# A change to a kernel

A Trainium2 kernel in raw Bass. Each change is traced through the code before it is run; then its result is given, and at the end why.

## The inputs

The reference program's inputs, by name, type and shape:

~~~text
L0_attn_x: float32 [32, 256, 128]
L0_attn_wq: float32 [128, 1024]
L0_attn_wk_down: float32 [128, 64]
L0_attn_wv_down: float32 [128, 64]
L0_attn_wk_up: float32 [32, 128]
L0_attn_wv_up: float32 [32, 128]
L0_attn_wo: float32 [1024, 128]
L0_ffn_switch_w: float32 [128, 8]
L0_ffn_switch_b: float32 [8]
L0_ffn_w1: float32 [8, 128, 512]
L0_ffn_b1: float32 [8, 512]
L0_ffn_w2: float32 [8, 512, 128]
L0_ffn_b2: float32 [8, 128]
L1_attn_w_qkv: float32 [384, 128]
L1_attn_w_out: float32 [128, 128]
L1_attn_b_out: float32 [128]
L1_ffn_w_gate: int32 [384, 128]
L1_ffn_w_up: int32 [384, 128]
L1_ffn_w_down: int32 [128, 384]
L2_attn_ln_gamma: float32 [128]
L2_attn_ln_beta: float32 [128]
L2_attn_W_in: float32 [128, 512]
L2_attn_b_in: float32 [512]
L2_attn_conv_w: float32 [256, 3]
L2_attn_conv_b: float32 [256]
L2_attn_W_delta: float32 [256, 256]
L2_attn_b_delta: float32 [256]
L2_attn_W_out: float32 [256, 128]
L2_attn_b_out: float32 [128]
L2_ffn_W1: float32 [8, 512, 128]
L2_ffn_b1: float32 [8, 512]
L2_ffn_W2: float32 [8, 128, 512]
L2_ffn_b2: float32 [8, 128]
L3_attn_w_in: float32 [256, 128]
L3_attn_b_in: float32 [256]
L3_attn_w_a: float32 [128, 1, 32]
L3_attn_b_a: float32 [128]
L3_attn_w_b: float32 [128, 1, 32]
L3_attn_b_b: float32 [128]
L3_attn_w_out: float32 [128, 256]
L3_attn_b_out: float32 [128]
L3_ffn_wqkv: float32 [2, 128, 1536]
L3_ffn_q_scale: float32 [2, 64]
L3_ffn_k_scale: float32 [2, 64]
L3_ffn_wo: float32 [2, 512, 128]
L3_ffn_ln_g: float32 [2, 128]
L3_ffn_ln_b: float32 [2, 128]
L3_ffn_w1: float32 [2, 128, 682]
L3_ffn_b1: float32 [2, 682]
L3_ffn_w2: float32 [2, 341, 128]
L3_ffn_b2: float32 [2, 128]
~~~

## The kernel

This version passes the check below. Parts that the changes do not touch are left out, as marked.

~~~python
import itertools
from contextlib import ExitStack
from dataclasses import dataclass
import numpy as np
import concourse.bass as bass
from concourse import mybir
F32 = mybir.dt.float32
I32 = mybir.dt.int32
U32 = mybir.dt.uint32
BF16 = mybir.dt.bfloat16
ALU = mybir.AluOpType
ACT = mybir.ActivationFunctionType
AX = mybir.AxisListType
P = 128
B, T = 32, 256
N = B * T
C = 512
ROUNDS = N // (2 * C)
PAIRS = B // 2
EPS = 1e-5
NEG = -3.0e38
PRIME = 64
HEADS, N_KV, LAT = 8, 2, 32
EXPERTS, FF0 = 8, 512
FT0 = FF0 // P
TOK = N // P
TILES = -(-(TOK + EXPERTS - 1) // 8) * 8
HD1, HID1 = 8, 384
INNER, TAPS2, GROUPS, INTER = 256, 3, 8, 512
# ... lines 30 to 32 left out
BLK = 32
class Step:
    def __init__(self, sem, by):
        self.sem, self.by, self.base, self.per = sem, by, by * PRIME, 0
        self.inc = (sem, by)
    def at(self, i, n=0):
        first = self.base + (n + 1) * self.by
        return (self.sem, i * (self.per * self.by) + first)
class Stage:
    def __init__(self, rounds, early=(), **per):
        self.rounds, self.early, self.per = rounds, early, per
    def __enter__(self):
        for name, per in self.per.items():
            STEPS[name].per = per
            STEPS[name].base += (name in self.early) * per * STEPS[name].by
    def __exit__(self, *_):
        for name, per in self.per.items():
            STEPS[name].base += self.rounds * per * STEPS[name].by
            STEPS[name].per = 0
STEPS = {}
NUMBER = []
COMPUTE = [
# ... lines 55 to 59 left out
    "a4", "g1", "g2", "g3", "g4", "g5", "t_add", "first",
    "spread", "spread_sb", "q_ps", "q_sb", "k_ps", "k_sb", "v_ps", "v_sb", "o_ps", "o_sb",
    "v_mixed", "rawmax", "qt_ps", "qt_sb", "kt_ps", "kt_sb", "ot_ps", "ot_sb",
    "value_ps", "high_ps", "padded", "tapped", "convolved", "value", "gate_ps", "gate", "delta_ps", "tanh", "delta", "b_scan", "swept", "both", "fused", "gelu",
# ... lines 64 to 66 left out
MOVES = ["loaded", "stored", "fetched0", "fetched1", "fetched2", "stored0", "stored1"]
POOL_MOVES = ["moved0", "moved1"]
X_MOVES = [f"x{k}" for k in range(8)]
def cols(i, u, width, parts=2):
    return bass.ds(i * (parts * width) + u * width, width)
def build(nc, a, out):
    ctx = ExitStack()
    with ctx:
        def keep(name, shape, dt=F32):
            return ctx.enter_context(nc.sbuf_tensor(name, shape, dt))
        STEPS.clear()
        NUMBER.clear()
        for n in COMPUTE:
            STEPS[n] = Step(ctx.enter_context(nc.semaphore(n)), 1)
        for n in MOVES:
            STEPS[n] = Step(ctx.enter_context(nc.semaphore(n)), 16)
        for n in X_MOVES:
            STEPS[n] = Step(ctx.enter_context(nc.semaphore(n)), 16)
            STEPS[n].base = 0
        for n in POOL_MOVES:
            STEPS[n] = Step(ctx.enter_context(nc.semaphore(n)), 16)
            STEPS[n].base = 0
        m = {
            "x": keep("x_res", [P, N]),
            "xn": keep("xn", [P, N + T]),
            "s": keep("s_branch", [P, N]),
            "ident": keep("ident", [P, P]),
            "mean": keep("mean_matrix", [P, P]),
# ... lines 95 to 97 left out
            "half": keep("minus_half", [P, 16]),
        }
        ps = ctx.enter_context(nc.psum_tensor("banks", [P, 8, C], F32))
        start(nc, m, a)
        first_layer(nc, ps, m, a)
        area = keep("weights", [P, AREA])
        lin, lin_pairs = linear_weights(area, a)
        scan, norm, scan_pairs = scan_weights(area, a)
        with ExitStack() as mem:
            raw = on_chip(nc, mem)("raw", P, 3, HID1, dt=I32)
            layer_norm(nc, ps, m, m["x"], m["xn"], ahead=lin_pairs)
# ... lines 109 to 119 stand in the diff
                gelu, gelu_pairs = gelu_weights(nc, mem, a, layer)
                local_attention(nc, ps, m, local[layer][0], gelu_pairs, gelu,
                                local[layer + 1][1] if layer + 1 < DEPTH else [], out if layer == DEPTH - 1 else None)
def on_chip(nc, mem):
    NUMBER.append(len(NUMBER))
    return lambda name, *shape, dt=F32: mem.enter_context(nc.sbuf_tensor(f"{name}_{NUMBER[-1]}", list(shape), dt))
def carve(area, *shapes):
    views, at = [], 0
    for shape in shapes:
        size = int(np.prod(shape))
# ... lines 130 to 134 left out
def fetch(sp, pairs):
    S = STEPS
    for dst, src in pairs:
        sp.dma_start(dst, src).then_inc(S["loaded"].sem, 16)
    sp.wait_ge(S["loaded"].sem, S["loaded"].base + 16 * len(pairs))
# ... lines 140 to 146 left out
def start(nc, m, a):
    S = STEPS
    with nc.Block() as block:
        @block.sync
        def _(sp):
            for k in range(8):
                at = slice(k * (N // 8), (k + 1) * (N // 8))
                sp.dma_start(m["x"][:, at], a["x"][:, at]).then_inc(S[f"x{k}"].sem, 16)
            for step in [step for step in S.values() if step.base]:
                sp.sem_inc(step.sem, step.base)
        @block.gpsimd
        def _(pool):
            pool.memset(m["ident"][:], 0.0).then_inc(S["g1"].sem, 1)
            pool.memset(m["mean"][:], 1.0 / P)
            pool.memset(m["xn"][:, N:], 0.0)
            pool.memset(m["eps"][:], EPS)
            pool.memset(m["half"][:], -0.5)
            pool.memset(m["causal"][:], 0.0)
            pool.memset(m["band"][:], 0.0).then_inc(S["g1"].sem, 1)
            pool.wait_ge(S["g1"].sem, PRIME + 2)
            pool.affine_select(out=m["ident"][:], in_=m["ident"][:], compare_op=ALU.not_equal, fill=1.0,
                               base=0, pattern=[[-1, P]], channel_multiplier=1)
            for qb in range(2):
                pool.affine_select(out=m["causal"][:, qb, :], in_=m["causal"][:, qb, :], compare_op=ALU.is_ge,
                                   fill=NEG, base=qb * P, pattern=[[-1, T]], channel_multiplier=1)
                last = pool.affine_select(out=m["band"][:, qb, :], in_=m["band"][:, qb, :], compare_op=ALU.is_ge,
                                          fill=NEG, base=qb * P, pattern=[[-1, T]], channel_multiplier=1)
            last.then_inc(S["g1"].sem, 1)
            pool.wait_ge(S["g1"].sem, PRIME + 3)
# ... lines 176 to 181 left out
def layer_norm(nc, ps, m, src, dst, ahead=(), clear=()):
    S, W = STEPS, 4
    R = N // (W * C)
    with ExitStack() as mem:
        buf = on_chip(nc, mem)
# ... lines 187 to 189 left out
        with Stage(R, mean=W, centered=W, squared=W, variance=W, logged=W, deviation=W, normed=W), nc.Block() as block:
            @block.gpsimd
            def _(pool):
                for part in clear:
                    pool.memset(part, 0.0).then_inc(S["g5"].sem, 1)
            @block.sync
            def _(sp):
                if clear:
                    sp.wait_ge(S["g5"].sem, S["g5"].base + len(clear))
                if ahead:
                    fetch(sp, ahead)
            @block.tensor
            def _(pe):
                for i in range(R):
                    for u in range(W):
                        pe.wait_ge(*S["centered"].at(i, u - W))
                        pe.matmul(ps[:, u, :], m["mean"][:], source(i, u), start=True, stop=True)\
                            .then_inc(*S["mean"].inc)
                    for u in range(W):
                        pe.wait_ge(*S["squared"].at(i, u))
                        pe.wait_ge(*S["logged"].at(i, u - W))
                        pe.matmul(ps[:, W + u, :], m["mean"][:], sq[:, u], start=True, stop=True)\
                            .then_inc(*S["variance"].inc)
# ... lines 213 to 228 left out
            def _(dve):
                for i in range(R):
                    for u in range(W):
                        dve.wait_ge(*S["mean"].at(i, u))
                        dve.wait_ge(*S["normed"].at(i, u - W))
                        dve.tensor_tensor(xc[:, u], source(i, u), ps[:, u, :], ALU.subtract)\
                            .then_inc(*S["centered"].inc)
                    for u in range(W):
                        dve.wait_ge(*S["deviation"].at(i, u))
                        dve.tensor_tensor(dst[:, cols(i, u, C, W)], xc[:, u], sd[:, u], ALU.mult).then_inc(*S["normed"].inc)
# ... lines 239 to 243 left out
def shift_in(pool, dst, src, i, u, width, free, parts=2, first=None):
    S = STEPS
    seqs = width // T
    pool.wait_ge(*free)
    pool.wait_ge(S["first"].sem, PRIME)
    for b in range(seqs):
        at = (i * (parts * width) + u * width if first is None else first) + b * T
        pool.tensor_copy(dst[0:64, b, :], src[0:64, bass.ds(at, T)])
        last = pool.tensor_copy(dst[64:128, b, 1:T], src[64:128, bass.ds(at, T - 1)])
# ... lines 253 to 262 left out
def first_layer(nc, ps, m, a):
    with ExitStack() as mem:
        buf = on_chip(nc, mem)
# ... lines 266 to 271 left out
        with ExitStack() as early:
            up_w, bias2 = on_chip(nc, early)("w1b1", P, EXPERTS, FF0 + FT0), on_chip(nc, early)("b2", P, EXPERTS, P)
            late = m["s"][:, N // 2:].rearrange("p (e f) -> p e f", e=EXPERTS)
            with ExitStack() as rows_mem:
                rows = on_chip(nc, rows_mem)("token_rows", P, TOK, P)
                first_norm(nc, ps, m, a, r, w, rows, sorted_x)
                route(nc, ps, r)
                weights = [(up_w[:, e, 0:FF0], a["L0_ffn_w1"][e]) for e in range(EXPERTS)] \
# ... lines 280 to 295 left out
    S, R = STEPS, ROUNDS * 2
    with ExitStack() as mem:
        buf = on_chip(nc, mem)
        xc, sq, sd = buf("ln_xc", P, 4, C), buf("ln_sq", P, 4, C), buf("ln_sd", P, 2, C)
        both, sb, zeros = buf("ident_switch", P, P + EXPERTS), buf("switch_b", P, EXPERTS), buf("zero_rows", P, 8, P)
# ... lines 301 to 303 left out
        early_in = (S["loaded"].sem, S["loaded"].base + 16 * len(early))
# ... lines 305 to 307 left out
        def tokens(c):
            return slice(c * C, (c + 1) * C)
        def tile_bank(c, k):
            return 4 + 2 * (c % 2) + k // 2, (k % 2) * (P + EXPERTS)
        with Stage(R, mean=1, centered=1, squared=1, variance=1, logged=1, deviation=1, normed=1, turned=1, turned_sb=1,
                   v1=1), nc.Block() as block:
            @block.gpsimd
            def _(pool):
                pool.tensor_copy(both[:, 0:P], m["ident"][:])
                pool.memset(zeros[:], 0.0).then_inc(S["g5"].sem, 1)
            @block.sync
            def _(sp):
                for dst, src in early:
                    sp.dma_start(dst, src).then_inc(S["loaded"].sem, 16)
                sp.wait_ge(*early_in)
                for dst, src in later:
                    sp.dma_start(dst, src).then_inc(S["loaded"].sem, 16)
                sp.wait_ge(S["g5"].sem, S["g5"].base + 1)
                for k in range(TILES // 8 + 1):
                    sp.dma_start(tile_rows(sorted_x, 8 * k, 8), zeros[:]).then_inc(S["loaded"].sem, 16)
                sp.wait_ge(S["loaded"].sem, S["loaded"].base + 16 * (len(early) + len(later) + TILES // 8 + 1))
            @block.tensor
            def _(pe):
                pe.wait_ge(S["g5"].sem, S["g5"].base + 1)
# ... lines 332 to 390 left out
                        dve.tensor_tensor(m["xn"][:, tokens(c - 2)], xc[:, (c - 2) % 4], sd[:, c % 2], ALU.mult)\
# ... lines 392 to 394 left out
        with Stage(1, prep=1, prep_sb=1), nc.Block() as block:
            @block.tensor
            def _(pe):
                for h in range(HEADS):
                    pe.matmul(ps[:, 0, h * LAT:(h + 1) * LAT], wqt[:, h], wkut[:], start=True, stop=True)
                for h in range(HEADS):
                    mm = pe.matmul(ps[32 * (h % 4):32 * (h % 4) + 32, 1, (h // 4) * P:(h // 4 + 1) * P], wvut[:],
                                   wo[:, h], start=True, stop=True)
                mm.then_inc(*S["prep"].inc)
            @block.vector
            def _(dve):
                low, high, causal = slice(0, 64), slice(64, P), m["causal"]
                dve.tensor_scalar(w["hide"][low, 0], causal[low, 0, 0:P], -1e30, None, ALU.max)
                dve.tensor_scalar(w["hide"][low, 1], causal[low, 1, 64:64 + P], -1e30, None, ALU.max)
                dve.tensor_scalar(w["hide"][high, 0], causal[high, 0, 64:64 + P], -1e30, None, ALU.max)
                dve.tensor_scalar(w["hide"][high, 1], causal[high, 0, 0:P], -1e30, None, ALU.max)
                dve.tensor_copy(w["one"][:], m["ident"][:])
                for c in range(2):
                    dve.tensor_copy(w["wk"][:, c], wkd[:, c * LAT:(c + 1) * LAT].unsqueeze(1).to_broadcast([P, 4, LAT]))
                dve.wait_ge(*S["prep"].at(0, 0))
                dve.tensor_scalar(w["wq"][:].rearrange("p c l -> p (c l)"), ps[:, 0, 0:2 * P], float(P) ** -0.5, None,
                                  ALU.mult)
                dve.tensor_copy(w["wv"][:], bank(ps, 1, 2, P)).then_inc(*S["prep_sb"].inc)
def latent_attention(nc, ps, m, w, first_pair, pairs, move, weights):
    S = STEPS
    W = 3 * P
    with ExitStack() as mem:
        buf = on_chip(nc, mem)
# ... lines 423 to 426 left out
        sums, rs = buf("row_sums", P, 2, 2, HEADS), buf("inv_sums", P, 2, HEADS)
# ... lines 428 to 538 left out
                            pool.tensor_copy(xf[:, u], m["xn"][:, at:at + T]).then_inc(*S["copied"].inc)
# ... lines 540 to 547 left out
            def _(sp):
                for dst, src in weights:
                    sp.dma_start(dst, src).then_inc(S["loaded"].sem, 16)
                sp.wait_ge(S["loaded"].sem, S["loaded"].base + 16 * len(weights))
# ... lines 552 to 589 left out
                                act.wait_ge(S["first"].sem, PRIME)
# ... lines 591 to 629 left out
def route(nc, ps, r):
    S = STEPS
    E = EXPERTS
    with ExitStack() as mem:
        buf = on_chip(nc, mem)
# ... lines 635 to 637 left out
        before, ones = buf("before", P, P), buf("ones", P, E * TOK)
        mx, oh, ex, big = buf("top", P, TOK), buf("chosen", P, TOK, E), buf("ex", P, TOK, E), buf("first_top", P, TOK)
        cnt, cum, pos = buf("count", P, E, TOK), buf("cum_count", P, E, TOK), buf("pos", P, E, TOK)
        ends, tiles, rows, adj = buf("row_ends", P, E + 1), buf("tile_ends", P, E + 1), buf("rows", P, E), buf("adj", P, E)
# ... lines 642 to 645 left out
        with Stage(1, v1=25, a1=1, m1=1), nc.Block() as block:
            @block.gpsimd
            def _(pool):
                pool.iota(ints[:, 0:E], pattern=[[-1, E]], base=E, channel_multiplier=0)
                pool.iota(ints[:, E:E + TOK], pattern=[[P, TOK]], base=0, channel_multiplier=0)
                pool.iota(ints[:, E + TOK:], pattern=[[1, TILES + 8]], base=0, channel_multiplier=0)
                pool.memset(before[:], 1.0)
                pool.memset(ends[:], 0.0)
                pool.memset(tiles[:], 0.0)
                pool.memset(ones[:], 1.0).then_inc(S["g5"].sem, 1)
                pool.wait_ge(S["g5"].sem, S["g5"].base + 1)
                pool.tensor_copy(nums[:], ints[:])
                pool.affine_select(out=before[:], in_=before[:], compare_op=ALU.is_ge, fill=0.0, base=-1,
                                   pattern=[[1, P]], channel_multiplier=-1).then_inc(S["g5"].sem, 1)
            @block.tensor
            def _(pe):
                pe.wait_ge(S["g5"].sem, S["g5"].base + 2)
                pe.wait_ge(*S["v1"].at(0, 4))
                flat = oh[:].rearrange("p k e -> p (k e)")
                pe.matmul(ps[:, 2, :], before[:], flat, start=True, stop=True)
                pe.matmul(ps[:, 3, :], ones[:, 0:P], flat, start=True, stop=True).then_inc(*S["m1"].inc)
            @block.scalar
            def _(act):
                act.wait_ge(*S["v1"].at(0, 1))
                act.activation(ex[:], lg[:], ACT.Exp).then_inc(*S["a1"].inc)
            @block.vector
            def _(dve):
                dve.wait_ge(S["g5"].sem, S["g5"].base + 2)
# ... lines 674 to 733 left out
    S = STEPS
    G, LAG = TILES // 4, 2
    with ExitStack() as mem:
        buf = on_chip(nc, mem)
        xs, xt, ys = buf("rows_in", P, 3, 4, P), buf("rows_turned", P, 2, C), buf("rows_out", P, 2, 4, P)
        w1, w2, hs = buf("w1b1_now", P, 2, FF0 + FT0), buf("w2b2_now", P, 4, FF0 + P), buf("hidden", P, 4, FT0, P)
        with Stage(1, turned=G, copied=G, up=TILES, gated=TILES, act_a=TILES, down=TILES, added=TILES, g1=TILES, g2=TILES,
                   fetched0=G // 3, fetched1=G // 3, fetched2=G // 3, stored0=G // 2, stored1=G // 2), nc.Block() as block:
            @block.sync
            def _(sp):
                def fetch(g):
                    sp.dma_start(xs[:, g % 3], tile_rows(sorted_x, 4 * g, 4)).then_inc(*S[f"fetched{g % 3}"].inc)
                for g in range(3):
                    fetch(g)
                for g in range(G):
                    sp.wait_ge(*S["added"].at(0, 4 * g + 3))
                    sp.dma_start(tile_rows(sorted_y, 4 * g, 4), ys[:, g % 2]).then_inc(*S[f"stored{g % 2}"].inc)
                    if g + 3 < G:
                        sp.wait_ge(*S["turned"].at(0, g))
                        fetch(g + 3)
                for u in range(2):
                    sp.wait_ge(*S[f"stored{u}"].at(0, G // 2 - 1))
# ... lines 756 to 786 left out
            def _(pool):
                for n in range(TILES):
                    e = pool.value_load(r["tile"][0:1, n:n + 1], min_val=0, max_val=EXPERTS - 1)
                    pool.wait_ge(*S["added"].at(0, n - 4))
                    pool.tensor_copy(w2[:, n % 4, 0:FF0], down_w[:, bass.ds(e, 1), :].rearrange("p a b -> p (a b)"))
                    pool.tensor_copy(w2[:, n % 4, FF0:], bias2[:, bass.ds(e, 1), :].rearrange("p a b -> p (a b)"))\
                        .then_inc(*S["g2"].inc)
# ... lines 794 to 813 left out
                    dve.tensor_copy(xt[:, g % 2], ps[:, 0]).then_inc(*S["copied"].inc)
# ... lines 815 to 832 left out
    S, R = STEPS, ROUNDS * 2
    with ExitStack() as mem:
        gate = on_chip(nc, mem)("gate", P, 2, C)
        with Stage(R, silu=1, turned=1, weighed=1, added=1), nc.Block() as block:
            @block.scalar
            def _(act):
                act.preload_act_table_set("silu_and_others")
                for c in range(R):
                    for k in range(4):
                        t = 4 * c + k
                        last = act.activation(got[:, t], got[:, t], ACT.Silu, scale=r["prob"][:, t:t + 1])
                    last.then_inc(*S["silu"].inc)
            @block.tensor
            def _(pe):
                for c in range(R):
                    pe.wait_ge(*S["silu"].at(c, 0))
                    pe.wait_ge(*S["weighed"].at(c, -4))
                    for k in range(4):
                        mm = pe.transpose(ps[:, c % 4, k * P:(k + 1) * P], got[:, 4 * c + k], m["ident"][:])
                    mm.then_inc(*S["turned"].inc)
            @block.vector
            def _(dve):
                for c in range(R + 1):
                    if c < R:
                        dve.wait_ge(*S["turned"].at(c, 0))
                        dve.wait_ge(*S["added"].at(c, -2))
                        dve.tensor_tensor(gate[:, c % 2], ps[:, c % 4], m["s"][:, c * C:(c + 1) * C], ALU.mult)\
                            .then_inc(*S["weighed"].inc)
                    if c >= 1:
                        x = m["x"][:, (c - 1) * C:c * C]
                        dve.wait_ge(*S["weighed"].at(c, -1))
                        dve.tensor_tensor(x, x, gate[:, (c - 1) % 2], ALU.add).then_inc(*S["added"].inc)
# ... lines 865 to 867 left out
def linear_attention(nc, ps, m, weights, ahead):
    S, R = STEPS, 2 * ROUNDS
    KV_AT, Q_AT, HEADS_AT, DEN_AT, OUT_AT = 0, 2, 3, 5, 6
    with ExitStack() as mem:
        buf = on_chip(nc, mem)
        wq, wout, bout = weights
# ... lines 874 to 880 left out
        def tokens(c):
            return slice(c * C, (c + 1) * C)
# ... lines 883 to 886 left out
        with Stage(1, kv_ps=R, q_ps=R, k_exp=R, k_relu=R, v_sb=R, q_exp=R, q_relu=R, k_phi=R, q_phi=R, heads_ps=R,
                   k_sum=R, k_heads=R, kv_heads=R, num_ps=R, den_ps=R, den=R, z_inv=R, weighed=R, o_ps=R,
                   o_sb=R), nc.Block() as block:
            @block.gpsimd
            def _(pool):
                pool.memset(va[:], 1.0)
                pool.memset(tiny[:], 1e-6)
                pool.memset(blocks[:], 1.0).then_inc(S["g5"].sem, 1)
                pool.wait_ge(S["g5"].sem, S["g5"].base + 1)
                view = blocks[:].rearrange("p (h d) -> p h d", d=HD1)
                pool.affine_select(out=view, in_=view, compare_op=ALU.is_ge, fill=0.0, base=0,
                                   pattern=[[-HD1, P // HD1], [0, HD1]], channel_multiplier=1)\
                    .then_inc(S["g5"].sem, 1)
                pool.wait_ge(S["g5"].sem, S["g5"].base + 2)
                pool.affine_select(out=view, in_=view, compare_op=ALU.is_ge, fill=0.0, base=HD1 - 1,
                                   pattern=[[HD1, P // HD1], [0, HD1]], channel_multiplier=-1)\
                    .then_inc(S["g5"].sem, 1)
            @block.sync
            def _(sp):
                fetch(sp, ahead)
# ... lines 907 to 959 left out
                act.wait_ge(S["g5"].sem, S["g5"].base + 3)
# ... lines 961 to 1003 left out
                dve.wait_ge(S["g5"].sem, S["g5"].base + 3)
# ... lines 1005 to 1020 left out
                        dve.tensor_tensor(y[:, n % 2], ps[:, num_bank(n)], z[:, n % 2], ALU.mult).then_inc(*S["weighed"].inc)
# ... lines 1022 to 1035 left out
def integer_ffn(nc, ps, m, raw, ahead, gb):
    S, R, W = STEPS, 2 * ROUNDS, 4
    FT = HID1 // P
    OUT_AT, IN_AT, ROWS_AT, BACK_AT = 4, 5, 6, 7
    TAIL = 5
    with ExitStack() as mem:
        buf = on_chip(nc, mem)
        w = buf("w_deq", P, 3, HID1)
        sg, hd, gate = buf("silu_gate", P, 3, C), buf("hid1", P, 3, C), buf("gate", P, 2, C)
        rows, rows2 = buf("ln_rows", P, 3, W, P), buf("ln_rows2", P, 2, W, P)
        st, mv = buf("ln_stats", P, 2, 2, W, 6), buf("ln_moments", P, 2, R, W, 2)
        rs, shift = buf("ln_scale", P, 2, R, W), buf("ln_shift", P, R, W)
        def tokens(c):
            return slice(c * C, (c + 1) * C)
# ... lines 1050 to 1052 left out
        with Stage(1, prep=2, gate_ps=FT * R, up=FT * R, act_a=FT * R, gated=FT * R, down=FT * R, silu=R, weighed=R,
# ... lines 1054 to 1056 left out
            def _(sp):
                fetch(sp, ahead)
# ... lines 1059 to 1133 left out
                            act.wait_ge(S["loaded"].sem, S["loaded"].base + 16 * len(ahead))
# ... lines 1135 to 1158 left out
                    dve.tensor_scalar(rs[:, 0, c], mv[:, 0, c, :, 1], EPS, None, ALU.add).then_inc(*S["m3"].inc)
# ... lines 1160 to 1187 left out
            def _(pool):
                for n in range(R + 1):
                    if n < R:
                        pool.wait_ge(*S["m3"].at(0, n))
                        pool.tensor_tensor(rs[:, 0, n], rs[:, 0, n], m["half"][:, 0:W], ALU.pow).then_inc(*S["deviation"].inc)
                    if n >= 1:
                        c = n - 1
                        pool.wait_ge(*S["rawmax"].at(0, c))
                        pool.tensor_tensor(rs[:, 1, c], rs[:, 1, c], m["half"][:, 0:W], ALU.pow).then_inc(*S["g2"].inc)
                        pool.wait_ge(*S["g2"].at(0, c))
                        pool.wait_ge(*S["turned"].at(0, c - 2))
                        for t in range(W):
                            last = pool.tensor_scalar(rows2[:, c % 2, t], rows[:, c % 3, t], mv[:, 1, c, t, 0:1],
# ... lines 1201 to 1203 left out
def scan_weights(area, a):
# ... lines 1205 to 1207 left out
    win, wdel, wout, bin_, cw, cb, bdel, bout, brow, cwrow, gb = w
# ... lines 1209 to 1216 left out
def scan_mixer(nc, ps, m, weights):
    S, R = STEPS, 2 * ROUNDS
    IT = INNER // P
    E = T + 1
    with ExitStack() as mem:
        buf = on_chip(nc, mem)
        win, wdel, wout, bin_, cw, cb, bdel, bout, brow, cwrow = weights
# ... lines 1224 to 1229 left out
        def tokens(c):
            return slice(c * C, (c + 1) * C)
# ... lines 1232 to 1235 left out
        with Stage(1, prep=3, prep_sb=1, value_ps=R, high_ps=R, padded=R, tapped=R, convolved=R, value=2 * R, gate_ps=2 * R, gate=2 * R, delta_ps=2 * R, tanh=2 * R, delta=2 * R,
                   b_scan=2 * R, swept=2 * R, both=2 * R, fused=2 * R, o_ps=R, added=R), nc.Block() as block:
            @block.tensor
            def _(pe):
# ... lines 1240 to 1252 left out
                def gate(c):
# ... lines 1254 to 1283 left out
            def _(act):
# ... lines 1285 to 1295 left out
                for c in range(R):
# ... lines 1297 to 1302 left out
                    for q in range(IT):
# ... lines 1304 to 1306 left out
                        act.activation(gt[:, c % 2, q], ps[:, 2 + q], ACT.Tanh, bias=half_b[:, 0, q:q + 1], scale=0.5)\
                            .then_inc(*S["gate"].inc)
# ... lines 1309 to 1318 left out
            def _(pool):
                pool.memset(vp[:], 0.0)
                pool.memset(dl[:], 0.0)
                pool.memset(bb[:], 0.0).then_inc(*S["prep_sb"].inc)
                pool.wait_ge(*S["prep_sb"].at(0, 0))
                for c in range(R):
                    for q in range(IT):
                        e = IT * c + q
                        pool.wait_ge(*S["tanh"].at(0, e))
                        pool.wait_ge(*S["swept"].at(0, e - 2 * IT))
                        pool.tensor_scalar(dl[:, c % 2, q, :, 0:T], by_seq(th[:, c % 2, q]), 0.5, 0.5, ALU.mult, ALU.add)\
                            .then_inc(*S["delta"].inc)
            @block.vector
            def _(dve):
                rows = cwrow[:].rearrange("p (e k) -> p k e", k=TAPS2)[:, :, 0:P]
                first, second = m["ident"][:, 0:1], m["ident"][:, 1:2]
# ... lines 1335 to 1338 left out
                dve.scalar_tensor_tensor(minus[:], first, -1.0, second, ALU.mult, ALU.subtract)
                dve.scalar_tensor_tensor(edge[:], rows[:, 1], first, rows[:, 0], ALU.mult, ALU.add)
# ... lines 1341 to 1349 left out
                def out(c):
                    dve.wait_ge(*S["o_ps"].at(0, c))
                    dve.scalar_tensor_tensor(m["s"][:, tokens(c)], ps[:, 6 + c % 2], bout[:, 0:1], m["xn"][:, tokens(c)],
                                             ALU.add, ALU.add).then_inc(*S["added"].inc)
# ... lines 1354 to 1362 left out
                for c in range(R):
# ... lines 1364 to 1378 left out
                            .then_inc(*S["swept"].inc)
                    for q in range(IT):
                        dve.wait_ge(*S["swept"].at(0, IT * c + q))
                        dve.tensor_tensor(sc[:, q, 0, :, 0:T], sc[:, q, 0, :, 0:T], sc[:, q, 1, :, 0:T], ALU.add)\
                            .then_inc(*S["both"].inc)
                    for q in range(IT):
                        dve.wait_ge(*S["both"].at(0, IT * c + q))
                        dve.wait_ge(*S["gate"].at(0, IT * c + q))
                        dve.wait_ge(*S["o_ps"].at(0, c - 2))
# ... lines 1388 to 1461 stand in the diff
    head = carve(area, (HEAD, 2, P))[0]
    rest = buf("toeplitz", P, 2 * BLK - HEAD, 2, P)
    bi, bt, bo = buf("bin3", P, 2), buf("bconv3", P, 2, BLK), buf("bout3", P, 1)
    win, wout = (m["causal"][:, q].rearrange("p (q e) -> p q e", q=2) for q in range(2))
    pairs = [(win, a["L3_attn_w_in"].rearrange("p (q e) -> p q e", q=2)),
             (wout, a["L3_attn_w_out"].rearrange("(q p) h -> p q h", p=P)),
             (bi[:], a["L3_attn_b_in"]), (bo[:], column(a["L3_attn_b_out"]))]
    W = 3 * BLK
    for q, (w, b) in enumerate((("L3_attn_w_a", "L3_attn_b_a"), ("L3_attn_w_b", "L3_attn_b_b"))):
        for j in range(4):
            rows = slice(BLK * j, BLK * j + BLK)
            for before in range(2):
                for part, lo, hi in ((head, 0, HEAD), (rest, HEAD, 2 * BLK)):
                    lo, hi = max(lo, q * BLK), min(hi, (q + 1) * BLK)
                    if lo < hi:
                        first = 0 if part is head else HEAD
                        pairs.append((part[rows, lo - first:hi - first, before, rows],
# ... lines 1479 to 1485 stand in the diff
    R = B // SEQS
    ZS, OUTS = SEQS, SEQS // 2
    CS = C // (SEQS * K)
    SETS = BLK // CS
    with ExitStack() as mem:
        buf = on_chip(nc, mem)
        head, rest, bi, bt, bo, win, wout = weights
        zt = buf("z_blocks", P, 2, BLK, SEQS, K)
        ob = buf("gated_chan", P, 2, 2, C)
# ... lines 1495 to 1498 left out
        def toep(q, ch, before):
            n = q * BLK + ch
            return head[:, n, before] if n < HEAD else rest[:, n - HEAD, before]
        with Stage(R, m1=ZS, a1=ZS, v1=ZS, m2=2 * SETS, v2=2 * SETS, a2=SETS, v3=SETS, v4=OUTS, m3=OUTS, a3=OUTS), \
                nc.Block() as block:
            @block.sync
            def _(sp):
                sp.wait_ge(*S["m2"].at(R - 1, 2 * SETS - 1))
                fetch(sp, ahead)
            @block.tensor
            def _(pe):
                for i in range(R):
                    for z in range(ZS):
                        pe.wait_ge(*S["a1"].at(i, z - 2))
                        pe.matmul(ps[:, z % 2, :], win[:, z % 2], m["xn"][:, bass.ds(i * (SEQS * T) + z // 2 * C, C)],
                                  start=True, stop=True).then_inc(*S["m1"].inc)
                    pe.wait_ge(*S["v1"].at(i, ZS - 1))
                    for n in range(2 * SETS):
# ... lines 1517 to 1523 left out
                        mm.then_inc(*S["m2"].inc)
                    for k in range(OUTS):
                        pe.wait_ge(*S["v4"].at(i, k))
                        pe.wait_ge(*S["a3"].at(i, k - 2))
                        for q in range(2):
                            mm = pe.matmul(ps[:, 6 + k % 2, :], wout[:, q], ob[:, k % 2, q], start=(q == 0), stop=(q == 1))
                        mm.then_inc(*S["m3"].inc)
            @block.scalar
            def _(act):
                act.preload_act_table_set("sigmoid_and_others")
                for i in range(R):
                    for z in range(ZS):
                        act.wait_ge(*S["m1"].at(i, z))
                        act.wait_ge(*S["v1"].at(i, z - 4))
# ... lines 1538 to 1543 left out
                    for k in range(OUTS):
                        act.wait_ge(*S["m3"].at(i, k))
                        act.wait_ge(S["first"].sem, PRIME)
                        act.activation(m["s"][:, bass.ds(i * (SEQS * T) + k * C, C)], ps[:, 6 + k % 2, :],
                                       ACT.Identity, bias=bo[:, 0:1]).then_inc(*S["a3"].inc)
            @block.vector
            def _(dve):
                def add_bias(i, n):
                    dve.wait_ge(*S["m2"].at(i, n))
# ... lines 1553 to 1557 left out
                def gate(i, g):
                    dve.wait_ge(*S["a2"].at(i, g))
                    for q in range(2):
                        last = dve.tensor_tensor(zt[:, q, g * CS:(g + 1) * CS],
# ... lines 1562 to 1564 left out
                    last.then_inc(*S["v3"].inc)
                for i in range(R):
# ... lines 1567 to 1578 left out
                    for k in range(OUTS):
                        dve.wait_ge(*S["m3"].at(i, k - 2))
                        for q in range(2):
                            seqs = zt[:, q, :, 2 * k:2 * k + 2]
                            last = dve.transpose(ob[:, k % 2, q].rearrange("p (b k t) -> p b k t", b=2, k=K),
# ... lines 1584 to 1586 left out
MISC = [("qt_sb", 1), ("added", -3), ("q_sb", 3), ("kt_sb", 1), ("k_sb", 3), ("v_sb", 1), ("ot_sb", -2)]
QT_AT, OUT_AT, Q_AT, KT_AT, K_AT, V_AT, OT_AT = range(7)
# ... lines 1589 to 1593 left out
def local_attention(nc, ps, m, weights, ahead, ffn_weights, after, out):
    S = STEPS
    QW = HEADS * DH
    R = TOK // 4
    with ExitStack() as mem:
# ... lines 1599 to 1603 left out
        st, tw = buf("qk_rot", P, 4, 2 * QW), buf("qk_cross", P, 2, 2 * QW)
# ... lines 1605 to 1609 left out
        sums, rs = buf("row_sums", P, 2, HEADS), buf("inv_sums", P, HEADS)
# ... lines 1611 to 1629 left out
        def pe_free(pe, i, k, j):
            u = len(MISC) * k + j - 2
            while u >= -4 * len(MISC):
                k, j = divmod(u, len(MISC))
                name, ahead = MISC[j]
# ... lines 1635 to 1638 left out
        def pe_scores(pe, i, k):
# ... lines 1640 to 1643 left out
            for par in range(2):
                rows = slice(64 * par, 64 * par + 64)
# ... lines 1646 to 1649 left out
            for c in range(4):
                for par in range(2):
                    rows = slice(64 * par, 64 * par + 64)
# ... lines 1653 to 1700 left out
            def _(sp):
                fetch(sp, ahead)
                sp.wait_ge(*S["o_ps"].at(R - 1, 3))
                for to, at in after:
                    sp.dma_start(to, at).then_inc(S["loaded"].sem, 16)
                sp.wait_ge(S["loaded"].sem, S["loaded"].base + 16 * (len(ahead) + len(after)))
                ffn.sp(sp)
# ... lines 1708 to 1947 left out
def gelu_ffn(nc, ps, m, mem, weights, ready, LR, out, hs_home, h_home, rows_home, wide_home):
    S, R = STEPS, 2 * ROUNDS
    FT = 3
    OUT_AT, ROWS_AT, BACK_AT = 7, 0, 1
# ... lines 1952 to 2164 left out
~~~

## The check

Each version is built for the chip and then run in the instruction-level simulator with its race detector on. The run must end, and the outputs must be finite and agree with the reference within bounds. A version can fail by a data race, a semaphore race, a deadlock, NaN or inf, wrong values, a read of memory that it has not written, or a refusal by the build. The simulator fills memory that was never written with NaN and refuses most reads of bytes that still belong to an earlier tile. The race detector takes semaphore waits and drains, with what follows from them, as order. Queue order serves between TensorE's matmuls and transposes, except in the row-tile case below; on another engine it does not order a compute instruction's write after an earlier compute instruction's read, whatever the distance. It also counts as data races, when nothing orders them, two engines on one PSUM bank and 32-partition quadrant, reads included; two matmuls from different row tiles of one tiling mode into one bank and quadrant; and two Pool instructions in which different Q7 cores both read or both write the same 16 partitions, the cores being counted from each operand's start partition. A wait on an engine's compute instruction covers its earlier compute instructions. Most reads of SBUF or PSUM bytes last written under another tensor's name are refused, padding included.

## Change 1, to the kernel above

~~~diff
--- before.py
+++ after.py
@@ -109,11 +109,10 @@
             linear_attention(nc, ps, m, lin, raw_pairs(raw, a))
             integer_ffn(nc, ps, m, raw, scan_pairs, norm)
         scan_mixer(nc, ps, m, scan)
-        grouped_ffn(nc, ps, m, a)
         local = [local_weights(area, a, layer) for layer in range(DEPTH)]
         with ExitStack() as mem:
             conv, conv_pairs, clear = conv_weights(nc, mem, m, area, a)
-            layer_norm(nc, ps, m, m["x"], m["xn"], ahead=conv_pairs, clear=clear)
+            grouped_ffn(nc, ps, m, a, conv_pairs, clear)
             conv_mixer(nc, ps, m, conv, local[0][1])
         for layer in range(DEPTH):
             with ExitStack() as mem:
@@ -1388,74 +1387,146 @@
                         dve.scalar_tensor_tensor(by_seq(fu[:, c % 2, q]), by_seq(gt[:, c % 2, q]), 1.0, sc[:, q, 0, :, 0:T],
                                                  ALU.add, ALU.mult).then_inc(*S["fused"].inc)
                 out(R - 1)
-def grouped_ffn(nc, ps, m, a):
-    S = STEPS
-    R = GROUPS // 2
+def grouped_ffn(nc, ps, m, a, ahead, clear):
+    S, R, W = STEPS, 2 * ROUNDS, 4
     IT = INTER // P
+    PREP_AT, FFN_AT, IN_AT, BACK_AT = 0, 2, 4, 6
+    EARLY = 4
     with ExitStack() as mem:
         buf = on_chip(nc, mem)
-        w1, w2 = buf("w1g", P, 2, IT, P), buf("w2g", P, 2, IT, P)
-        b1, b2 = buf("b1g", P, 2, IT), buf("b2g", P, 2)
-        wc, bc = buf("wc", P, 2, P), buf("bc", P, 2)
-        gate = buf("gate", P, 2, C)
-        with Stage(R, fetched0=4, fetched1=4, m1=2, v1=2, m2=4, silu=4, weighed=4, added=4), nc.Block() as block:
+        w1, w2, b1 = buf("w1g", P, 2, IT, P), buf("w2g", P, 2, IT, P), buf("b1g", P, 2, IT)
+        b2, wc, bc = buf("b2g", P, 2), buf("wc", P, 2, P), buf("bc", P, 2)
+        gate, rows = buf("gate", P, 2, C), buf("ln_rows", P, 2, W, P)
+        st, mv = buf("ln_stats", P, 2, W, 6), buf("ln_moments", P, R, W, 2)
+        rs, shift = buf("ln_scale", P, R, W), buf("ln_shift", P, R, W)
+        def tokens(c):
+            return slice(c * C, (c + 1) * C)
+        with Stage(1, fetched0=2 * GROUPS, fetched1=2 * GROUPS, m1=GROUPS, v1=GROUPS, m2=R, silu=R, weighed=R, added=R, mean=R,
+                   squared=R, variance=R, m3=R, deviation=R, centered=R, scaled=R, copied=R, normed=R), nc.Block() as block:
             @block.sync
             def _(sp):
-                for i in range(R):
-                    for u in range(2):
-                        g = i * 2 + u
-                        sp.wait_ge(*S["v1"].at(i, u - 2))
-                        for dst, src in ((w1[:, u], a["L2_ffn_W1"][bass.ds(g, 1)].rearrange(
-                                              "g (c p) h -> p (g c) h", p=P)),
-                                         (w2[:, u], a["L2_ffn_W2"][bass.ds(g, 1)].rearrange(
-                                             "g (c p) h -> p (g c) h", p=P)),
-                                         (b1[:, u], a["L2_ffn_b1"][:, bass.ds(g * IT, IT)]),
-                                         (b2[:, u:u + 1], a["L2_ffn_b2"][bass.ds(g, 1)].rearrange("g p -> p g"))):
-                            sp.wait_ge(S["first"].sem, PRIME)
-                            sp.dma_start(dst, src).then_inc(*S[f"fetched{u}"].inc)
+                def weights(g):
+                    u = g % 2
+                    sp.wait_ge(*S["v1"].at(0, g - 2))
+                    sp.wait_ge(S["first"].sem, PRIME)
+                    for dst, src in ((w1[:, u], a["L2_ffn_W1"][g].rearrange("(c p) h -> p c h", p=P)),
+                                     (w2[:, u], a["L2_ffn_W2"][g:g + 1].rearrange("g (c p) h -> p (g c) h", p=P)),
+                                     (b1[:, u], a["L2_ffn_b1"][:, g * IT:(g + 1) * IT]),
+                                     (b2[:, u:u + 1], a["L2_ffn_b2"][g:g + 1].rearrange("g p -> p g"))):
+                        sp.dma_start(dst, src).then_inc(*S[f"fetched{u}"].inc)
+                for g in range(GROUPS - 1):
+                    weights(g)
+                sp.wait_ge(S["g5"].sem, S["g5"].base + len(clear))
+                for dst, src in ahead[:12]:
+                    sp.dma_start(dst, src).then_inc(S["loaded"].sem, 16)
+                weights(GROUPS - 1)
+                for dst, src in ahead[12:]:
+                    sp.dma_start(dst, src).then_inc(S["loaded"].sem, 16)
+                sp.wait_ge(S["loaded"].sem, S["loaded"].base + 16 * len(ahead))
             @block.tensor
             def _(pe):
-                for i in range(R):
-                    for u in range(2):
-                        pe.wait_ge(*S[f"fetched{u}"].at(i, 3))
-                        pe.wait_ge(*S["v1"].at(i, u - 2))
-                        for c in range(IT):
-                            pe.matmul(ps[:, u, 0:P], w1[:, u, c], w2[:, u, c], start=(c == 0), stop=(c == IT - 1))
-                        for c in range(IT):
-                            mm = pe.matmul(ps[:, u, P:P + 1], w2[:, u, c], b1[:, u, c:c + 1], start=(c == 0),
-                                           stop=(c == IT - 1))
-                        mm.then_inc(*S["m1"].inc)
-                    for u in range(2):
-                        pe.wait_ge(*S["v1"].at(i, u))
-                        for c in range(2):
-                            k = 2 * u + c
-                            pe.wait_ge(*S["silu"].at(i, k - 2))
-                            pe.matmul(ps[:, 2 + k % 2, :], wc[:, u], m["xn"][:, bass.ds(i * (4 * C) + k * C, C)],
-                                      start=True, stop=True).then_inc(*S["m2"].inc)
+                def fold(g):
+                    u = g % 2
+                    pe.wait_ge(*S[f"fetched{u}"].at(0, 4 * (g // 2) + 3))
+                    pe.wait_ge(*S["v1"].at(0, g - 2))
+                    for c in range(IT):
+                        pe.matmul(ps[:, PREP_AT + u, 0:P], w1[:, u, c], w2[:, u, c], start=(c == 0), stop=(c == IT - 1))
+                    for c in range(IT):
+                        mm = pe.matmul(ps[:, PREP_AT + u, P:P + 1], w2[:, u, c], b1[:, u, c:c + 1], start=(c == 0),
+                                       stop=(c == IT - 1))
+                    mm.then_inc(*S["m1"].inc)
+                fold(0)
+                for c in range(-1, R + 5):
+                    if c >= 0 and c % 2 == 1 and c // 2 + 1 < GROUPS:
+                        fold(c // 2 + 1)
+                    if c + 1 < R:
+                        pe.wait_ge(*S["v1"].at(0, (c + 1) // 2))
+                        pe.wait_ge(*S["silu"].at(0, c - 1))
+                        pe.matmul(ps[:, FFN_AT + (c + 1) % 2], wc[:, (c + 1) // 2 % 2], m["xn"][:, tokens(c + 1)], start=True,
+                                  stop=True).then_inc(*S["m2"].inc)
+                    if 0 <= c - 2 < R:
+                        n = c - 2
+                        pe.wait_ge(*S["added"].at(0, n))
+                        pe.wait_ge(*S["scaled"].at(0, n - 2))
+                        for t in range(W):
+                            mm = pe.transpose(ps[:, IN_AT + n % 2, t * P:(t + 1) * P],
+                                              m["x"][:, n * C + t * P:n * C + (t + 1) * P], m["ident"][:])
+                        mm.then_inc(*S["mean"].inc)
+                    if 0 <= c - 5 < R:
+                        n = c - 5
+                        pe.wait_ge(*S["scaled"].at(0, n))
+                        pe.wait_ge(*S["normed"].at(0, n - 2))
+                        for t in range(W):
+                            mm = pe.transpose(ps[:, BACK_AT + n % 2, t * P:(t + 1) * P], rows[:, n % 2, t], m["ident"][:])
+                        mm.then_inc(*S["copied"].inc)
             @block.scalar
             def _(act):
                 act.preload_act_table_set("silu_and_others")
-                for i in range(R):
-                    for k in range(4):
-                        act.wait_ge(*S["m2"].at(i, k))
-                        act.wait_ge(*S["added"].at(i, k - 2))
-                        act.activation(gate[:, k % 2], ps[:, 2 + k % 2, :], ACT.Silu, bias=bc[:, k // 2:k // 2 + 1])\
-                            .then_inc(*S["silu"].inc)
+                for c in range(R + 6):
+                    if c < R:
+                        act.wait_ge(*S["m2"].at(0, c))
+                        act.wait_ge(*S["added"].at(0, c - 2))
+                        act.activation(gate[:, c % 2], ps[:, FFN_AT + c % 2], ACT.Silu,
+                                       bias=bc[:, c // 2 % 2:c // 2 % 2 + 1]).then_inc(*S["silu"].inc)
+                    if 0 <= c - 4 < R:
+                        n = c - 4
+                        act.wait_ge(*S["centered"].at(0, n))
+                        act.wait_ge(*S["copied"].at(0, n - 2))
+                        for t in range(W):
+                            last = act.activation(rows[:, n % 2, t], ps[:, IN_AT + n % 2, t * P:(t + 1) * P], ACT.Identity,
+                                                  scale=rs[:, n, t:t + 1], bias=shift[:, n, t:t + 1])
+                        last.then_inc(*S["scaled"].inc)
+                    if 0 <= c - 6 < R:
+                        n = c - 6
+                        act.wait_ge(*S["copied"].at(0, n))
+                        act.activation(m["xn"][:, tokens(n)], ps[:, BACK_AT + n % 2], ACT.Copy).then_inc(*S["normed"].inc)
             @block.vector
             def _(dve):
-                for i in range(R):
-                    for u in range(2):
-                        dve.wait_ge(*S["m1"].at(i, u))
-                        dve.wait_ge(*S["silu"].at(i, 2 * u + 1 - 4))
-                        dve.tensor_tensor(bc[:, u:u + 1], ps[:, u, P:P + 1], b2[:, u:u + 1], ALU.add)
-                        dve.tensor_copy(wc[:, u], ps[:, u, 0:P]).then_inc(*S["v1"].inc)
-                    for k in range(4):
-                        at = m["s"][:, bass.ds(i * (4 * C) + k * C, C)]
-                        x = m["x"][:, bass.ds(i * (4 * C) + k * C, C)]
-                        dve.wait_ge(*S["silu"].at(i, k))
-                        dve.tensor_tensor(gate[:, k % 2], gate[:, k % 2], at, ALU.mult).then_inc(*S["weighed"].inc)
-                        dve.wait_ge(*S["weighed"].at(i, k))
-                        dve.tensor_tensor(x, x, gate[:, k % 2], ALU.add).then_inc(*S["added"].inc)
+                def folded(g):
+                    u = g % 2
+                    dve.wait_ge(*S["m1"].at(0, g))
+                    dve.wait_ge(*S["silu"].at(0, 2 * g - 3))
+                    dve.tensor_tensor(bc[:, u:u + 1], ps[:, PREP_AT + u, P:P + 1], b2[:, u:u + 1], ALU.add)
+                    dve.tensor_copy(wc[:, u], ps[:, PREP_AT + u, 0:P]).then_inc(*S["v1"].inc)
+                folded(0)
+                for c in range(R + 5):
+                    if 0 <= c - 4 < R:
+                        n = c - 4
+                        dve.wait_ge(*S["deviation"].at(0, n))
+                        dve.scalar_tensor_tensor(shift[:, n], mv[:, n, :, 0], -1.0, rs[:, n], ALU.mult, ALU.mult)\
+                            .then_inc(*S["centered"].inc)
+                    if 0 <= c - 1 < R:
+                        n = c - 1
+                        dve.wait_ge(*S["silu"].at(0, n))
+                        dve.tensor_tensor(gate[:, n % 2], gate[:, n % 2], m["s"][:, tokens(n)], ALU.mult)\
+                            .then_inc(*S["weighed"].inc)
+                    if c >= 0 and c % 2 == 1 and c // 2 + 1 < GROUPS:
+                        folded(c // 2 + 1)
+                    if 0 <= c - 1 < R:
+                        dve.wait_ge(*S["weighed"].at(0, c - 1))
+                        dve.tensor_tensor(m["x"][:, tokens(c - 1)], m["x"][:, tokens(c - 1)], gate[:, (c - 1) % 2], ALU.add)\
+                            .then_inc(*S["added"].inc)
+                    if 0 <= c - 3 < R:
+                        n = c - 3
+                        dve.wait_ge(*S["mean"].at(0, n))
+                        for t in range(W):
+                            last = dve.bn_stats(st[:, n % 2, t], ps[:, IN_AT + n % 2, t * P:(t + 1) * P])
+                        last.then_inc(*S["squared"].inc)
+                        dve.wait_ge(*S["squared"].at(0, n))
+                        for t in range(W):
+                            last = dve.bn_aggr(mv[:, n, t], st[:, n % 2, t])
+                        last.then_inc(*S["variance"].inc)
+                        dve.wait_ge(*S["variance"].at(0, n))
+                        dve.tensor_scalar(rs[:, n], mv[:, n, :, 1], EPS, None, ALU.add).then_inc(*S["m3"].inc)
+            @block.gpsimd
+            def _(pool):
+                for n in range(R):
+                    for part in clear[:EARLY] if n == 0 else clear[n + EARLY - 1:n + EARLY]:
+                        pool.memset(part, 0.0).then_inc(S["g5"].sem, 1)
+                    pool.wait_ge(*S["m3"].at(0, n))
+                    pool.tensor_tensor(rs[:, n], rs[:, n], m["half"][:, 0:W], ALU.pow).then_inc(*S["deviation"].inc)
+        S["g5"].base += len(clear)
+        S["loaded"].base += 16 * len(ahead)
 HEAD = 10
 def conv_weights(nc, mem, m, area, a):
     buf = on_chip(nc, mem)
@@ -1479,7 +1550,7 @@
                                       bass.AP(a[w].tensor, (BLK * j + lo - q * BLK) * W + 1 + BLK * before,
                                               [[1, BLK], [W, hi - lo], [1, BLK]])))
             pairs.append((bt[rows, q], bass.AP(a[b].tensor, BLK * j, [[0, BLK], [1, BLK]])))
-    return (head, rest, bi, bt, bo, win, wout), pairs, [head, rest[:, 0:BLK], rest[:, BLK:]]
+    return (head, rest, bi, bt, bo, win, wout), pairs, [head] + [rest[:, k:k + 9] for k in range(0, 2 * BLK - HEAD, 9)]
 def conv_mixer(nc, ps, m, weights, ahead):
     S = STEPS
     SEQS, K = 16, T // BLK
~~~

### Trace

1. The hunks, in order.
 - `build`: `conv_weights` is now called before `grouped_ffn`. `grouped_ffn` takes `conv_pairs, clear`, and the `layer_norm` ahead of `conv_mixer` goes.
 - `grouped_ffn` buffers: `w1, w2, b1, b2, wc, bc, gate` stay; `rows, st, mv, rs, shift` are new. Banks: 0-1 fold, 2-3 FFN, 4-5 transposes in, 6-7 transposes back.
 - Stage: one round, with `mean ... normed` counted R=16 times.
 - SP: weight fetch per group, then `ahead` in two parts around `weights(7)`.
 - PE, ACT, DVE: software pipelines over chunk c. Pool: clears plus the power.
 - `conv_weights`: the clear list becomes `head` plus nine-wide slices of `rest`.

2. Does the clear list still cover everything? `rest` is 2*32-10 = 54 wide. `range(0, 54, 9)` gives 0, 9, ..., 45, six parts of 9, or 54. With `head` that is 7 parts. Pool takes `clear[:4]` at n=0, then `clear[4:5]`, `[5:6]`, `[6:7]` at n=1, 2, 3, and empty slices later. There are seven increments of g5, and SP waits for base+7, so no partial count serves. Every `ahead` DMA follows that wait.

3. Does conv memory collide with something live? `win, wout` lie in `m["causal"]`, which no line of the new `grouped_ffn` reads. `head` lies in `area`, whose scan weights were used by the preceding `scan_mixer` block. `rest` has its own allocation.
 Space: the new buffers take 4096+4096+32+8+1024+8+4096+4096+192+512+256+256 = 18672 bytes beside the conv tensors. The removed `layer_norm` held `xc`, `sq` and `sd` beside them, each indexed by u in 0..3 at width C. That suggests 24576 bytes, though their declarations are left out. No growth shows.

4. Increments against the Stage. Groups of one parity are 4, with 4 DMAs each, so 16 = `2*GROUPS` units for each `fetched`. `m1` and `v1` have 8: fold(0) plus c=1,3,...,13, which gives fold(1..7), and the DVE has the same condition. `m2` runs for c+1=0..15. `mean` has n=c-2 to 15 at c=17. `copied` has n=c-5 to 15 at c=20, the last trip of `range(-1, R+5)`. ACT's `scaled` ends at c=19 and `normed` at c=21, inside R+6. DVE's `centered` ends at c=19, inside R+5; `squared`, `variance` and `m3` end at c=18. All are 16. The list of semaphore names is partly left out, so "scaled" cannot be checked there.

5. Can the weight fetch be met by different DMAs? `weights(g)` waits `v1.at(0, g-2)`. v1(g-2) follows m1(g-2), which follows PE's full wait on `fetched`. So when fold(g) waits for `4*(g//2)+3`, no DMA of g+2 has been issued and the count is exact. The same v1 covers the PE reads of w1, w2, b1 and the DVE read of b2, the instruction before it. The Trainium skill's DMA page warns that two DMAs sharing a semaphore can fill each other's count; here only the full total is awaited. The `loaded` total, 16*36, is awaited once, at the end.

6. Deadlock through g5: SP stops before `weights(7)` until clears up to n=3 are issued, which needs m3(2). DVE does m3(2) at c=5, where folded(3) is the newest fold. weights(6) needs only v1(4), at DVE c=7. Nothing for m3(2) needs weights(7), so this closes.

7. Pipeline start. PE: fold(0), m2(0) after v1(0), m2(1); c=1 fold(1), m2(2) after silu(0); c=2 m2(3), then mean(0) after added(0). DVE: c=1 weighed(0), folded(1) after m1(1), added(0). ACT c=2 needs m2(2) and added(0). DVE c=3 needs silu(2), m1(2), mean(0); PE c=3 starts with fold(2), so m1(2) does not wait on v1(2).

8. Pipeline middle, at c=7. PE: fold(4) needs v1(2); m2(8) needs v1(4), silu(6); mean(5) needs added(5), scaled(3); copied(2) needs scaled(2), normed(0). DVE: centered(3) needs deviation(3), from m3(3) at c=6; then silu(6), m1(4), mean(4) from PE c=6. ACT: m2(7) from PE c=6, added(5), centered(3) at the head of DVE c=7, copied(1) from PE c=6. Normed(0) was ACT c=6, after copied(0) from PE c=5. Each need lies in an earlier trip or earlier in the same trip without a return edge. The tail drops clauses and adds none. No cycle.

9. PSUM: could DVE and ACT meet in banks 4-5? ACT's `scaled(n)` waits centered(n), which follows deviation(n), m3(n) and bn_stats(n). PE rewrites that bank at n+2 after scaled(n). Banks 6-7 are rewritten after normed(n-2), banks 2-3 after silu two chunks back. Banks 0-1 are rewritten after v1(g-2), which covers both DVE reads. The PSUM page of the Trainium skill says `first_mm` clears bits over the whole bank; the bias matmuls start after the product group in columns 0:P has finished, so no open sum is lost.

10. SBUF reuse.
 - `gate[:, c%2]`: ACT waits added(c-2).
 - `rows[:, n%2]`: ACT waits copied(n-2).
 - `wc/bc`: folded(g) waits silu(2g-3), the last chunk of group g-2; ACT had waited for m2 of that chunk, so the PE reads are done too.
 - `st[:, n%2]`: queue order on DVE would not serve for bn_stats(n) after bn_aggr(n-2), but DVE waited variance(n-2) earlier. That closes the write-after-read.
 - `xn[tokens(n)]`: ACT overwrites what PE's m2(n) read; ACT's own silu(n) had waited m2(n).
 - `x`: PE reads after added(n), and nobody writes that chunk again.

11. Statistics chain: `bn_stats` then a wait on squared, `bn_aggr` then a wait on variance, `tensor_scalar` to rs, Pool's power after m3, `shift` after deviation. ACT reads Pool's rs through centered(n), which waited deviation(n). Pool touches SBUF only, every operand starting at partition 0, so cores keep their own 16 partitions.

12. Values: chunk c belongs to group c//2, as `i*(4*C)+k*C` with u=k//2 had it. `W1[g]` rearranged "(c p) h -> p c h" gives w1[p, c, h], the old layout. The in-transpose puts tokens on partitions, so the moments run over the 128 features. x*rs - mean*rs is transposed back to `xn`, matching `layer_norm` without gain. `m["half"]` holds -0.5. Identity and Copy need no fresh table, since the Trainium skill's ScalarE page says cheap functions such as copy and identity are in every set.

13. First reads: `mv`, `rs`, `shift`, `rows` are all written per n before use; `rest` and `head` are wholly cleared before the block DMAs. `g5` and `loaded` bases are advanced after the Stage by 7 and 16*36.

14. No fault stands. The riskiest access is the in-place overwrite of `xn` by ACT's Copy, closed by `act.wait_ge(*S["m2"].at(0, c))`; next is the reuse of `st`, closed by the wait on `variance`. What remains unseen is the name list and the exact space total. The forecast is a pass.

Verdict before the run: it passes the check (chance of passing: 88 in 100).

### Result

The version passed the check. It also gave the right result on a Trainium2 chip.

## Why change 1 passed

A near version failed with a data race:

~~~text
PsumBankConflict: PSUM bank conflict (core 0): DVE READ(banks) and the earlier PE WRITE(banks) both use PSUM bank 0, partitions 0-31, and nothing orders them: the earlier instruction is PE instruction #4330 and engine DVE is only synchronized with PE instructions through #4322.
Prior Instruction I-17388 :  PE Matmult out=[dt.float32@banks_set+128:[[4096, 128], [1, 1]]] in=[dt.float32@b1g_16_set+3:[[8, 128], [1, 1]], dt.float32@w2g_16_set+384:[[1024, 128], [1, 128]]] start_tensor_calc=False stop_tensor_calc=True tile_size=(128, 128) tile_position=(0, 0)  update:S[m1]++1
[cut]
~~~

From that version to this one:

~~~diff
--- before.py
+++ after.py
@@ -1438,5 +1438,5 @@
                 fold(0)
                 for c in range(-1, R + 5):
-                    if c % 2 == 1 and c // 2 + 1 < GROUPS:
+                    if c >= 0 and c % 2 == 1 and c // 2 + 1 < GROUPS:
                         fold(c // 2 + 1)
                     if c + 1 < R:
@@ -1501,5 +1501,5 @@
                         dve.tensor_tensor(gate[:, n % 2], gate[:, n % 2], m["s"][:, tokens(n)], ALU.mult)\
                             .then_inc(*S["weighed"].inc)
-                    if c % 2 == 1 and c // 2 + 1 < GROUPS:
+                    if c >= 0 and c % 2 == 1 and c // 2 + 1 < GROUPS:
                         folded(c // 2 + 1)
                     if 0 <= c - 1 < R:
~~~

PE's loop is the weakest place. `for c in range(-1, R + 5)` begins at c=-1, and in Python `-1 % 2` is 1 and `-1 // 2 + 1` is 0. Only `c >= 0` in `if c >= 0 and c % 2 == 1 and c // 2 + 1 < GROUPS:` stops a second `fold(0)` there. With it, `fold` runs for 0 and then at c=1, 3, ..., 13 for 1 to 7: eight m1 increments, one per `folded`.

The near version lacks the guard. The first `fold(0)` meets DVE's wait on m1; the second waits only on conditions already met and rewrites bank 0 while DVE may read it. The message fits: a fold is 8 matmuls, and #4330 minus #4322 is 8. The PE write takes `b1g` at +3 and `w2g` at +384, the last bias matmul of an even group. The reader is likely `folded(0)`; the message does not name it.

The rule comes from the check and the PSUM page: two engines must not use one bank and quadrant unordered. The guard added on DVE changes nothing, because its loop is `range(R + 5)`. The surplus increment would also let each later `folded(g)` start one fold early (not run).

The trace in hindsight. The forecast was right. Step 4 decided the fold pairing with the count of eight from "c=1,3,...,13", but it never tested c=-1, where the near version breaks; the guard that protects that trip is not named. Steps 5 to 10 close the other real risks: the bank reuse, `gate`, `st`, `xn`, and the g5 stop before `weights(7)`. The pass settles the doubts about the left-out semaphore names (step 4) and the space (step 3), whose comparison rested on undeclared `xc`, `sq` and `sd`.

To carry over. When a software pipeline's loop is started at a negative trip, evaluate each parity and floor-division condition at that trip in Python arithmetic, and count the producer's semaphore increments against the consumer's waits.
